# Gated cross-attention followed by a top-4 mixture-of-experts feed-forward layer

A Trainium2 kernel in raw Bass, and a series of changes to it. Each change is traced through the code, then its result is given.

A first phase handles the four batches: ACT, DVE, PE and Pool form the sparse gates and the router logits, and Pool scatters token slots to DRAM. DVE then writes `tile_tab`, whose columns give each 128-row tile its slot offset, its expert's half of `w` and the weight chunks to split during that tile. In the tile loop, unrolled by four, ACT loads slots, rounds high parts and scales outputs, Pool gathers rows and adds results, PE transposes and multiplies, and DVE forms low parts and the gate. While one expert's tiles run from one half of `w`, ACT and DVE split the next expert's four chunks into the other half; half 1 lies on bytes that first-phase buffers also used. Counting semaphores order the engines; `y_ps` starts at 1 and gains 1 with each `down`.

## The inputs

The reference program's inputs, by name, type and shape:

~~~text
x: float32 [4, 512, 512]
ctx_512: float32 [4, 512, 128]
L0_xattn_Wq: float32 [128, 128]
L0_xattn_Wk: float32 [128, 128]
L0_xattn_gamma_raw: float32 []
L0_ffn_router_weight: float32 [16, 512]
L0_ffn_router_bias: float32 [16]
L0_ffn_gate_up_proj: float32 [16, 512, 1024]
L0_ffn_gate_up_proj_bias: float32 [16, 1024]
L0_ffn_down_proj: float32 [16, 512, 512]
L0_ffn_down_proj_bias: float32 [16, 512]
~~~

## The kernel

This version passes the check below. Parts that the changes do not touch are left out, as marked.

~~~python
import concourse.bass as bass
from concourse import mybir
from contextlib import ExitStack
P = 128
NB, N, H = 4, 512, 512
C = 128
HEADS = 4
E, TOP_K, D = 16, 4, 512
RT = N // P
NT = NB * RT
TOKENS = NB * N
HC = H // P
KEEP = max(1, int(N * 0.3))
SIM_SCALE = 1.0 / ((C // HEADS) ** 0.5 * HEADS)
ALPHA, LIMIT = 1.702, 7.0
EPS = 1e-5
NEG = -3.0e38
GAINS = (0.8, 0.7, 0.6, 0.5, 0.4, 0.3)
QUANTILE, DENSITY = 0.54, 0.345
AIM = KEEP - 4.5
BIG = 2.0 ** 100
UNROLL = 4
TILES = -(-(TOKENS * TOP_K // P + E - 1) // UNROLL) * UNROLL
SLOTS = E * TOKENS
GU = 2 * D
WIDE = GU + H
TABLE = TILES + 4
LAPS = TILES // UNROLL
AT_ONCE = 2
def xattn_moe_kernel(nc, x, ctx_in, wq, wk, gamma_raw, rw, rb, gup, gupb, dwn, dwnb, out):
    f32r = mybir.dt.float32r
    fp32, u32, i32 = mybir.dt.float32, mybir.dt.uint32, mybir.dt.int32
    ALU = mybir.AluOpType
    ACT = mybir.ActivationFunctionType
    AX = mybir.AxisListType
    x_v = x.rearrange("b (r p) h -> p (b r) h", p=P)
    ctx_v = ctx_in.rearrange("b (r p) c -> p (b r) c", p=P)
    out_v = out.rearrange("b n h -> (b n) h")
    gup_v = gup.rearrange("e (c p) d -> e p c d", p=P)
    dwn_v = dwn.rearrange("e (c p) h -> e p c h", p=P)
    xn_d = nc.dram_tensor("xn_rows", [TOKENS + P, H], fp32, kind="Internal").ap()
    acc_d = nc.dram_tensor("acc_rows", [TOKENS + P, H], fp32, kind="Internal").ap()
    slot_d = nc.dram_tensor("slot_rows", [SLOTS + P, 2], u32, kind="Internal").ap()
    ctx = ExitStack()
    with ctx:
        def sb(name, shape, dt=fp32):
            return ctx.enter_context(nc.sbuf_tensor(name, shape, dt))
        def sem(name):
            return ctx.enter_context(nc.semaphore(name))
        banks = [ctx.enter_context(nc.psum_tensor(f"bank{i}", [P, 512], fp32)) for i in range(2)]
        bank67 = [ctx.enter_context(nc.psum_tensor(f"bank{i}", [P, 512], fp32)) for i in range(2, 4)]
        psG = [ctx.enter_context(nc.psum_tensor(f"gate_up_ps{i}", [P, GU], fp32)) for i in range(2)]
# ... lines 53 to 58 left out
        ps_rank = ps_m[:, 64:64 + RT * E]
        ps_rw = ps_m[:, 128:128 + HC * E]
        ps_ok = ps_m[:, 256:256 + RT]
        ps_scT = ps_t[0][0:E, :]
        ps_x, ps_h = banks
        ps_y = bank67
        raw_w = sb("raw_w", [P, HC, WIDE])
        raw_b = sb("raw_b", [P, HC, GU // HC])
        bgu = sb("bgu", [P, 2, GU])
        gslot = sb("gslot", [P, UNROLL, 2], u32)
        aslot = sb("aslot", [P, UNROLL, 2], u32)
        ident = sb("ident", [P, P])
        tile_tab = sb("tile_tab", [1, 9, TABLE], i32)
        laps_tab = sb("laps_tab", [1, 1], i32)
        slot_i = sb("slot_i", [P, NT * TOP_K], u32)
        payload = sb("payload", [P, NT * TOP_K, 2], u32)
        at = -(-nc.sbuf_base // 64) * 64
        half_bytes = 2 * HC * WIDE * 4
        w = nc.alloc_sbuf_tensor_at("w", [P, 2, 2, HC, WIDE], f32r, offset=at)
        even_half = sb("even_half", [P, half_bytes // 4 + 16])
        free = [at + 2 * half_bytes]
        def tile_sb(name, shape, dt=fp32):
            n = 4
            for d in shape[1:]:
                n *= d
            t = nc.alloc_sbuf_tensor_at(name, shape, dt, offset=free[0])
            free[0] += -(-n // 64) * 64
            return t
# ... lines 87 to 98 left out
        rw_sb = sb("rw_sb", [E, H])
        rwT = sb("rwT", [P, HC * E])
        rb_sb = sb("rb_sb", [P, E])
        bd_sb = sb("bd_sb", [E, H])
# ... lines 103 to 105 left out
        slot0_e = sb("slot0_e", [P, E])
        token_id = sb("token_id", [P, NT], i32)
        gam = sb("gam", [P, 4])
        eps_c = sb("eps_c", [P, 1])
# ... lines 110 to 120 left out
        okf = sb("okf", [P, 1])
        oki = sb("oki", [P, 1], i32)
        guess = sb("guess", [P, RT])
        nguess = sb("nguess", [P, 2, RT])
# ... lines 125 to 131 left out
        A = sb("A", [P, RT, N])
        pads = (SLOTS + P) // P
        pad_i = A[:, 0, 0:pads].bitcast(i32)
        pad_rows = A[:].rearrange("p r n -> p (r n)")[:, N:N + 2 * pads].bitcast(i32).rearrange("p (a t) -> p a t", t=2)
        zero_rows = A[:, 3, :]
        x1 = sb("x1", [P, RT, N])
# ... lines 138 to 160 left out
        posk = sb("posk", [P, RT, TOP_K])
        base_out = x1
        cnt = sb("cnt", [1, E])
        jtab = sb("jtab", [1, E])
        til = sb("til", [1, E])
        cum = sb("cum", [1, 2, E])
        ttab = sb("ttab", [1, TABLE])
        alt = sb("alt", [1, E])
        flat_a, flat_x = A[0:1].rearrange("p r n -> p (r n)"), xn2T[0:1].rearrange("p r n -> p (r n)")
        cmp_t = flat_a[:, 0:TABLE * E].rearrange("p (t e) -> p t e", e=E)
        tf = flat_a[:, TABLE * E:TABLE * (E + 8)].rearrange("p (w t) -> p w t", w=8)
        cmp_w = flat_x[:, 0:TABLE * E].rearrange("p (t e) -> p t e", e=E)
        ncmp = flat_x[:, TABLE * E:TABLE * E + E * E].rearrange("p (t e) -> p t e", e=E)
        lapj = sb("lapj", [1, LAPS])
        S = {}
        for name in ("const_in", "ctx_in_s", "bias_in", "pad_out", "pool_c", "dve_c", "wT_ps", "wT_done", "gam_done",
                     "ctxT_ps", "ctxT_done", "q_ps", "k_ps", "qk_done", "s_ps", "s_done", "sig_done",
                     "a_done", "at_ps", "x1_done", "var1", "sd1", "aff1", "base_done", "var2", "sd2", "aff2",
                     "xn2_done", "xn2_out", "xt_ps", "xt_done", "logit_ps", "dl_done", "ex_done", "hot_done",
                     "rank_ps", "dense_done", "scT_ps", "scT_done", "bd_ps", "bo_done", "acc_out", "slots_done",
                     "payload_done", "scat", "chain", "cnt_ps", "table_done", "guess_done", "counted", "moved", "ok_done", "ok_ps",
                     "raw_in", "hi_done", "lo_done", "xT_ps", "xh_done", "xl_done", "gu_ps", "gu_read", "gc_done", "sg_done",
                     "h_done", "hT_ps", "hh_done", "hl_done", "y_ps", "y_done", "added",
                     "fin", "all_added", "achain", "pchain", "turn"):
            S[name] = sem(name)
        x_in = [sem(f"x_in{b}") for b in range(NB)]
        gslot_in = [sem(f"gslot_in{k}") for k in range(UNROLL)]
        aslot_in = [sem(f"aslot_in{k}") for k in range(UNROLL)]
        gathered = [sem(f"gathered{k}") for k in range(UNROLL)]
        def known(T, below=1):
            return isinstance(T, int) and T < below
        def entry(eng, row, T, lo, hi):
            cell = tile_tab[0:1, row, T:T + 1] if isinstance(T, int) else tile_tab[0:1, row, bass.ds(T, 1)]
            return eng.value_load(cell, min_val=lo, max_val=hi)
        def final_lap(eng):
            return eng.value_load(laps_tab[0:1, 0:1], min_val=TOKENS * TOP_K // P // UNROLL - 1, max_val=LAPS - 1)
        def slot_count(T, k):
            return 16 * ((T - k) // UNROLL + 1) if isinstance(T, int) else 4 * (T - k) + 16
        block = ctx.enter_context(nc.Block())
        @block.sync
        def _(sp):
# ... lines 202 to 214 left out
            def load_expert(e):
                gate_up, down, bias = (gup_v[e], dwn_v[e], gupb[e:e + 1, :]) if isinstance(e, int) else (
                    gup_v[bass.ds(e, 1)].rearrange("a p c d -> p (a c) d"),
                    dwn_v[bass.ds(e, 1)].rearrange("a p c d -> p (a c) d"), gupb[bass.ds(e, 1), :])
                sp.dma_start(raw_w[:, :, 0:GU], gate_up).then_inc(S["raw_in"], 16)
                sp.dma_start(raw_w[:, :, GU:WIDE], down).then_inc(S["raw_in"], 16)
                sp.dma_start(raw_b[:].rearrange("p c d -> p (c d)"), bias.broadcast_to([P, GU])).then_inc(S["raw_in"], 16)
            load_expert(0)
            for b in range(NB):
# ... lines 224 to 227 left out
                sp.dma_start(acc_d[rows, :].rearrange("(r p) h -> p r h", p=P), base_out[:]).then_inc(S["acc_out"], 16)
            with sp.Fori(1, E) as e:
                sp.wait_ge(S["lo_done"], HC * e)
                load_expert(e)
            sp.wait_ge(S["all_added"], 1)
# ... lines 233 to 235 left out
        def _(pool):
# ... lines 237 to 248 left out
            pool.iota(token_id[:], pattern=[[P, NT]], base=0, channel_multiplier=1).then_inc(c, 1)
            pool.iota(pad_i, pattern=[[1, (SLOTS + P) // P]], base=0, channel_multiplier=1).then_inc(c, 1)
            pool.iota(jtab[:], pattern=[[P, E]], base=0, channel_multiplier=0, **kw).then_inc(c, 1)
            pool.iota(ttab[:], pattern=[[1, TABLE]], base=0, channel_multiplier=0, **kw).then_inc(c, 1)
            pool.memset(alt[:], -1.0).then_inc(c, 1)
            pool.iota(lapj[:], pattern=[[UNROLL, LAPS]], base=0, channel_multiplier=0, **kw).then_inc(c, 1)
# ... lines 255 to 258 left out
            def link(ins):
                n[0] += 1
                ins.then_inc(S["pchain"], 1)
                pool.wait_ge(S["pchain"], n[0])
            scattered = [0]
            def scatter(batches, count):
                for k in range(scattered[0], min(scattered[0] + count, batches * RT * TOP_K)):
                    if k == 0:
                        pool.wait_ge(S["pad_out"], 48)
                    if k % (RT * TOP_K) == 0:
                        pool.wait_ge(S["payload_done"], k // (RT * TOP_K) + 1)
                    pool.indirect_dma_start(slot_d, bass.IndirectOffsetOnAxis(slot_i[:, k:k + 1], 0),
                                            payload[:, k, :], None).then_inc(S["scat"], 16)
                    scattered[0] += 1
            for b in range(NB):
                for it, gain in enumerate(GAINS):
                    for h in range(2):
                        rr = slice(2 * h, 2 * h + 2)
                        pool.wait_ge(S["counted"], RT * (len(GAINS) * b + it) + 2 * h + 2)
                        link(pool.tensor_scalar(step_u[:, h, 0:2], signs[:, b % 2, rr], float(N - 2 * AIM),
                                                -gain / 2, ALU.add, ALU.mult))
                        link(pool.tensor_tensor(step_u[:, h, 2:4], step_u[:, h, 0:2], slope[:, b % 2, rr], ALU.mult))
# ... lines 281 to 284 left out
                pool.wait_ge(S["raw_in"], 48)
                pool.tensor_copy(w[:, 0, 0, b, :], raw_w[:, b, :]).then_inc(S["hi_done"], 1)
                pool.tensor_copy(bgu[:, 0, b * (GU // HC):(b + 1) * (GU // HC)], raw_b[:, b, :])
                pool.wait_ge(S["hi_done"], b + 1)
                pool.tensor_tensor(w[:, 0, 1, b, :], raw_w[:, b, :], w[:, 0, 0, b, :].bitcast(fp32),
                                   ALU.subtract).then_inc(S["lo_done"], 1)
            scatter(NB, NT * TOP_K)
            pool.wait_ge(S["scat"], 16 * NT * TOP_K)
# ... lines 293 to 295 left out
            def gather(T, k):
                pool.wait_ge(gslot_in[k], slot_count(T, k))
                if not known(T, UNROLL):
                    pool.wait_ge(S["xT_ps"], T - UNROLL + 1)
                pool.sem_inc(S["turn"], 1)
                pool.indirect_dma_start(xg[:, k, :], None, xn_d,
                                        bass.IndirectOffsetOnAxis(gslot[:, k, 0:1], 0)).then_inc(gathered[k], 16)
            def add(T, k):
                pool.wait_ge(S["y_done"], T + 1)
                if not known(T):
                    pool.wait_ge(S["added"], 16 * T)
                pool.sem_inc(S["turn"], 1)
                pool.indirect_dma_start(acc_d, bass.IndirectOffsetOnAxis(aslot[:, k, 0:1], 0),
                                        yb[:, k % 2, :], None, compute_op=ALU.add).then_inc(S["added"], 16)
            def step(T, k):
                gather(T + 2, (k + 2) % UNROLL)
                if not known(T):
                    add(T - 1, (k - 1) % UNROLL)
            pool.wait_ge(S["table_done"], 1)
            final = final_lap(pool)
            gather(0, 0)
            gather(1, 1)
            for T in range(UNROLL):
                step(T, T)
            with pool.Fori(1, final + 1) as lap:
                for k in range(UNROLL):
                    step(UNROLL * lap + k, k)
            add(UNROLL * final + (UNROLL - 1), UNROLL - 1)
            pool.wait_ge(S["added"], 16 * UNROLL * final + 16 * UNROLL)
            pool.sem_inc(S["all_added"], 1)
            for k in range(2):
                pool.wait_ge(gathered[k], 16 * final + 32)
            pool.wait_ge(aslot_in[0], 16 * final + 32)
            pool.wait_ge(gslot_in[2], 16 * final + 32)
            pool.sem_inc(S["turn"], 1)
        @block.scalar
        def _(act):
            n = [0]
            def link(ins):
                n[0] += 1
                ins.then_inc(S["achain"], 1)
                act.wait_ge(S["achain"], n[0])
            act.wait_ge(S["const_in"], 96)
            nc.scalar.activation(gam[:, 1:2], gam[:, 0:1], ACT.Sigmoid).then_inc(S["gam_done"], 1)
            def front(b):
# ... lines 341 to 356 left out
            def search(b):
                act.wait_ge(S["var1"], b + 1)
                nc.scalar.activation(sd1[:], mv1[:, :, :, 1], ACT.Sqrt, bias=eps_c[:]).then_inc(S["sd1"], 1)
                act.wait_ge(S["guess_done"], b + 1)
                if b:
                    act.wait_ge(S["counted"], RT * len(GAINS) * b)
                for it in range(len(GAINS)):
                    for r in range(RT):
                        if it and r % 2 == 0:
                            act.wait_ge(S["moved"], 2 * (len(GAINS) * b + it - 1) + r // 2 + 1)
                        nc.scalar.activation(junk[:, r, :], sim[:, b % 2, r, :], ACT.Sign, bias=nguess[:, b % 2, r:r + 1],
                                             accum_out=signs[:, b % 2, r:r + 1]).then_inc(S["counted"], 1)
            def gates(b):
                if b:
                    act.wait_ge(S["x1_done"], RT * b)
                    act.wait_ge(S["at_ps"], RT * b)
                else:
                    act.wait_ge(S["pad_out"], 48)
                for r in range(RT):
                    nc.scalar.activation(A[:, r, :], sim[:, b % 2, r, :], ACT.Sigmoid, scale=SIM_SCALE).then_inc(S["sig_done"], 1)
                act.wait_ge(S["aff1"], b + 1)
                for r in range(RT):
                    nc.scalar.activation(x_sb[:, RT * b + r, :], x_sb[:, RT * b + r, :], ACT.Identity,
                                         bias=b1[:, r:r + 1], scale=s1[:, r:r + 1]).then_inc(S["base_done"], 1)
# ... lines 381 to 406 left out
                if b + 1 < NB:
                    search(b + 1)
                norm(b)
                if b + 1 < NB:
                    gates(b + 1)
                if b + 2 < NB:
                    front(b + 2)
            act.wait_ge(S["table_done"], 1)
            act.wait_ge(S["slots_done"], 1)
            act.wait_ge(S["acc_out"], 16 * NB)
            act.wait_ge(S["xn2_out"], 16 * NB)
            act.wait_ge(S["cnt_ps"], 1)
            def load_slots(T, k, buf, done, off=None):
                off = entry(act, 0, T, 0, SLOTS) if off is None else off
                act.dma_start(buf[:, k, :], slot_d[bass.ds(off, P), :]).then_inc(done[k], 16)
            def high_x(T, k):
                act.wait_ge(S["xT_ps"], T + 1)
                if not known(T, 2):
                    act.wait_ge(S["gu_ps"], T - 1)
                nc.scalar.copy(xh[:, k % 2, :], ps_x[:]).then_inc(S["xh_done"], 1)
            def high_h(T, k):
                act.wait_ge(S["hT_ps"], T + 1)
                if not known(T, 2):
                    act.wait_ge(S["y_ps"], T)
                nc.scalar.copy(hh[:, k % 2, :], ps_h[:]).then_inc(S["hh_done"], 1)
            def sigmoid(T, k):
                act.wait_ge(S["gc_done"], T + 1)
                if not known(T):
                    act.wait_ge(S["h_done"], T)
                nc.scalar.activation(sg[:], gc[:], ACT.Sigmoid, scale=ALPHA).then_inc(S["sg_done"], 1)
            def scale_y(T, k):
                act.wait_ge(aslot_in[k], slot_count(T, k))
                act.wait_ge(S["y_ps"], T + 2)
                if not known(T, 2):
                    act.wait_ge(S["added"], 16 * (T - 1))
                nc.scalar.mul(yb[:, k % 2, :], ps_y[k % 2][:],
                              aslot[:, k, 1:2].bitcast(fp32)).then_inc(S["y_done"], 1)
            def split_high(T, k):
                some, first, end = entry(act, 5, T, 0, 1), entry(act, 3, T, 0, HC - 1), entry(act, 4, T, 0, HC)
                buf, got, freed = entry(act, 6, T, 0, 1), entry(act, 7, T, 1, 48 * E), entry(act, 8, T, 1, TABLE)
                with act.If(some):
                    with act.Fori(first, end) as c:
                        act.wait_ge(S["raw_in"], got)
                        act.wait_ge(S["y_ps"], freed)
                        nc.scalar.copy(w[:, bass.ds(buf, 1), 0, bass.ds(c, 1), :].rearrange("p a c d -> p (a c d)"),
                                       raw_w[:, bass.ds(c, 1), :].rearrange("p c d -> p (c d)")).then_inc(S["hi_done"], 1)
            def step(T, k):
                load_slots(T + 3, (k + 3) % UNROLL, gslot, gslot_in)
                off = entry(act, 0, T + 1, 0, SLOTS)
                if not known(T):
                    high_h(T - 1, (k - 1) % UNROLL)
                high_x(T + 1, (k + 1) % UNROLL)
                sigmoid(T, k)
                split_high(T, k)
                if not known(T):
                    scale_y(T - 1, (k - 1) % UNROLL)
                if not known(T, 3):
                    act.wait_ge(S["added"], 16 * (T - 2))
                load_slots(T + 1, (k + 1) % UNROLL, aslot, aslot_in, off)
            final = final_lap(act)
            for T in range(3):
                load_slots(T, T, gslot, gslot_in)
            load_slots(0, 0, aslot, aslot_in)
            high_x(0, 0)
            for T in range(UNROLL):
                step(T, T)
            with act.Fori(1, final + 1) as lap:
                for k in range(UNROLL):
                    step(UNROLL * lap + k, k)
            high_h(UNROLL * final + (UNROLL - 1), UNROLL - 1)
            scale_y(UNROLL * final + (UNROLL - 1), UNROLL - 1)
        @block.tensor
        def _(pe):
            T_ = nc.tensor.transpose
            pe.wait_ge(S["pool_c"], 5)
            pe.wait_ge(S["const_in"], 96)
            T_(ps_k[:, 0:P], wq_sb[:], ident[:])
            T_(ps_k[:, P:2 * P], wk_sb[:], ident[:])
            for c in range(HC):
                last = T_(ps_rw[:, c * E:(c + 1) * E], rw_sb[:, c * P:(c + 1) * P], ident[0:E, 0:E])
            last.then_inc(S["wT_ps"], 1)
# ... lines 488 to 507 left out
            for b in range(NB):
# ... lines 509 to 523 left out
                for r in range(RT):
                    i = RT * b + r
                    pe.wait_ge(S["xn2_done"], i + 1)
                    if i >= 2:
                        pe.wait_ge(S["xt_done"], i - 1)
                    for c in range(HC):
                        last = T_(ps_t[r % 2][:, c * P:(c + 1) * P], xn2[:, r, c * P:(c + 1) * P], ident[:])
                    last.then_inc(S["xt_ps"], 1)
# ... lines 532 to 534 left out
                for r in range(RT):
                    for c in range(HC):
                        last = nc.tensor.matmul(ps_logit[:, r * E:(r + 1) * E], xn2T[:, r, c * P:(c + 1) * P],
                                                rwT[:, c * E:(c + 1) * E], start=(c == 0), stop=(c == HC - 1))
                last.then_inc(S["logit_ps"], 1)
                pe.wait_ge(S["hot_done"], b + 1)
# ... lines 541 to 557 left out
            pe.wait_ge(S["table_done"], 1)
            pe.sem_inc(S["y_ps"], 1)
            pe.wait_ge(S["bo_done"], NT)
            def tr_x(T, k):
                pe.wait_ge(gathered[k], slot_count(T, k))
                if not known(T):
                    pe.wait_ge(S["xl_done"], T)
                for c in range(HC):
                    last = T_(ps_x[:, c * P:(c + 1) * P], xg[:, k, c * P:(c + 1) * P], ident[:])
                last.then_inc(S["xT_ps"], 1)
            def tr_h(T, k):
                pe.wait_ge(S["h_done"], T + 1)
                if not known(T):
                    pe.wait_ge(S["hl_done"], T)
                for c in range(HC):
                    last = T_(ps_h[:, c * P:(c + 1) * P], hb[:, k % 2, c * P:(c + 1) * P], ident[:])
                last.then_inc(S["hT_ps"], 1)
            def product(out_ps, high, low, buf, cols):
                n_mm = 3 * HC
                m = 0
                for c in range(HC):
                    rows = slice(c * P, (c + 1) * P)
                    for lhs, part in ((high, 0), (high, 1), (low, 0)):
                        last = nc.tensor.matmul(out_ps, lhs[:, rows],
                                                w[:, bass.ds(buf, 1), part, c, cols].rearrange("p a d -> p (a d)"),
                                                start=(m == 0), stop=(m == n_mm - 1))
                        m += 1
                return last
            def gate_up(T, k, half, buf):
                cols = slice(half * 512, (half + 1) * 512)
                last = product(psG[k % 2][:, cols], xh[:, k % 2, :], xl[:, k % 2, :], buf, cols)
                if half:
                    last.then_inc(S["gu_ps"], 1)
            def down(T, k, buf):
                pe.wait_ge(S["hl_done"], T + 1)
                if not known(T, 2):
                    pe.wait_ge(S["y_done"], T - 1)
                product(ps_y[k % 2][:], hh[:, k % 2, :], hl[:, k % 2, :], buf, slice(GU, WIDE)).then_inc(S["y_ps"], 1)
            def step(T, k):
                buf, need = entry(pe, 1, T, 0, 1), entry(pe, 2, T, HC, HC * E)
                pe.wait_ge(S["lo_done"], need)
                pe.wait_ge(S["xl_done"], T + 1)
                if not known(T, 2):
                    pe.wait_ge(S["gu_read"], T - 1)
                gate_up(T, k, 0, buf)
                if not known(T):
                    tr_h(T - 1, (k - 1) % UNROLL)
                tr_x(T + 1, (k + 1) % UNROLL)
                gate_up(T, k, 1, buf)
                if not known(T):
                    down(T - 1, (k - 1) % UNROLL, entry(pe, 1, T - 1, 0, 1))
# ... lines 609 to 620 left out
        def _(dve):
            n = [0]
            V = nc.vector
            def link(ins):
                n[0] += 1
                ins.then_inc(S["chain"], 1)
                dve.wait_ge(S["chain"], n[0])
            def send(ins):
                n[0] += 1
                ins.then_inc(S["chain"], 1)
            def join():
                dve.wait_ge(S["chain"], n[0])
# ... lines 633 to 648 left out
            def prepare(b):
# ... lines 650 to 665 left out
                V.scalar_tensor_tensor(out=nguess[:, b % 2, :], in0=sd1[:, 0, :], scalar=-QUANTILE, in1=mv1[:, 0, :, 0],
                                       op0=ALU.mult, op1=ALU.subtract).then_inc(S["guess_done"], 1)
                link(V.reciprocal(rs[:], sd1[:, 1, :]))
                link(V.tensor_scalar(rs[:], rs[:], gam[:, 3:4], None, ALU.mult))
                link(V.tensor_tensor(b1[:], mv1[:, 1, :, 0], rs[:], ALU.mult))
                link(V.tensor_scalar(b1[:], b1[:], -1.0, None, ALU.mult))
                V.tensor_scalar(s1[:], rs[:], 1.0, None, ALU.add).then_inc(S["aff1"], 1)
            def thresholds(b):
                dve.wait_ge(S["moved"], 2 * len(GAINS) * (b + 1))
# ... lines 675 to 706 left out
            for b in range(NB):
# ... lines 708 to 739 left out
                link(V.tensor_tensor(b2[:], mv[:, :, 0], r2[:], ALU.mult))
                V.tensor_scalar(b2[:], b2[:], -1.0, None, ALU.mult).then_inc(S["aff2"], 1)
                dve.wait_ge(S["logit_ps"], b + 1)
                link(V.tensor_tensor(logit[:], ps_logit.rearrange("p (r e) -> p r e", e=E),
                                     rb_sb[:].unsqueeze(1).broadcast_to([P, RT, E]), ALU.add))
                for r in range(RT):
                    link(V.max(best[:, r, :], logit[:, r, :]))
                    link(V.max_index(best_i[:, r, :], best[:, r, :], logit[:, r, :]))
                V.tensor_tensor(dl[:], best[:, :, 0:TOP_K], best[:, :, 0:1].broadcast_to([P, RT, TOP_K]),
                                ALU.subtract).then_inc(S["dl_done"], 1)
                link(V.tensor_copy(ek[:], best_i[:, :, 0:TOP_K]))
                link(V.tensor_tensor(hot[:].rearrange("p r k e -> p (r k) e"),
# ... lines 752 to 788 left out
            link(V.tensor_reduce(til[:], ncmp, AX.X, ALU.add))
            link(V.tensor_scalar(til[:], til[:], 1.0, None, ALU.max))
            link(V.tensor_copy(cum[:, 0, :], til[:]))
            src = 0
            for s in (1, 2, 4, 8):
                link(V.tensor_tensor(cum[:, 1 - src, s:E], cum[:, src, s:E], cum[:, src, 0:E - s], ALU.add))
                link(V.tensor_copy(cum[:, 1 - src, 0:s], cum[:, src, 0:s]))
                src = 1 - src
            link(V.tensor_scalar(lapj[:], lapj[:], cum[:, src, E - 1:E], None, ALU.is_lt))
            link(V.tensor_reduce(tf[:, 0, 0:1], lapj[:], AX.X, ALU.add))
            link(V.tensor_scalar(laps_tab[:], tf[:, 0, 0:1], -1.0, None, ALU.add))
            link(V.tensor_tensor(cmp_t, ttab[:].unsqueeze(2).broadcast_to([1, TABLE, E]),
                                 cum[:, src, :].unsqueeze(1).broadcast_to([1, TABLE, E]), ALU.is_ge))
            link(V.tensor_reduce(tf[:, 0, :], cmp_t, AX.X, ALU.add))
            link(V.tensor_tensor(cmp_w, cmp_t, til[:].unsqueeze(1).broadcast_to([1, TABLE, E]), ALU.mult))
            link(V.tensor_reduce(tf[:, 1, :], cmp_w, AX.X, ALU.add))
            link(V.tensor_tensor(cmp_w, cmp_t, alt[:].unsqueeze(1).broadcast_to([1, TABLE, E]), ALU.mult))
            link(V.tensor_reduce(tf[:, 2, :], cmp_w, AX.X, ALU.add))
            link(V.tensor_tensor(tf[:, 3, :], ttab[:], tf[:, 1, :], ALU.subtract))
            link(V.tensor_scalar(tf[:, 3, :], tf[:, 3, :], float(P), None, ALU.mult))
            link(V.scalar_tensor_tensor(out=tf[:, 3, :], in0=tf[:, 0, :], scalar=float(TOKENS), in1=tf[:, 3, :],
                                        op0=ALU.mult, op1=ALU.add))
            link(V.tensor_scalar(tf[:, 3, :], tf[:, 3, :], float(SLOTS), None, ALU.min))
            tabs = lambda row: tf[:, row, 0:TABLE - 1]
            link(V.tensor_tensor(tabs(4), tf[:, 0, 1:TABLE], tabs(0), ALU.subtract))
            link(V.tensor_scalar(tabs(4), tabs(4), float(HC), None, ALU.mult))
            link(V.tensor_tensor(tabs(5), ttab[:, 0:TABLE - 1], tabs(1), ALU.subtract))
            link(V.tensor_scalar(tabs(5), tabs(5), float(AT_ONCE), None, ALU.mult))
            link(V.tensor_scalar(tabs(6), tabs(5), float(AT_ONCE), float(HC), ALU.add, ALU.min))
            link(V.tensor_tensor(tabs(6), tabs(6), tabs(4), ALU.max))
            link(V.tensor_scalar(tabs(5), tabs(5), float(HC), None, ALU.min))
            link(V.tensor_tensor(tabs(7), tabs(6), tabs(5), ALU.is_gt))
            link(V.tensor_scalar(tabs(4), tabs(0), float(E - 1), None, ALU.is_lt))
            link(V.tensor_tensor(tabs(7), tabs(7), tabs(4), ALU.mult))
            link(V.tensor_scalar(tabs(5), tabs(5), float(HC - 1), None, ALU.min))
            ints = lambda row: tile_tab[:, row, 0:TABLE - 1]
            link(V.tensor_copy(ints(0), tabs(3)))
            link(V.tensor_scalar(ints(8), tabs(1), 1.0, None, ALU.add))
            link(V.tensor_copy(ints(1), tabs(2)))
            link(V.tensor_scalar(tabs(0), tabs(0), float(E - 1), None, ALU.min))
            link(V.tensor_scalar(ints(2), tabs(0), 1.0, float(HC), ALU.add, ALU.mult))
            link(V.tensor_copy(ints(3), tabs(5)))
            link(V.tensor_copy(ints(4), tabs(6)))
            link(V.tensor_copy(ints(5), tabs(7)))
            link(V.tensor_scalar(ints(6), tabs(2), -1.0, 1.0, ALU.mult, ALU.add))
            link(V.tensor_scalar(tabs(0), tabs(0), 2.0, 48.0, ALU.add, ALU.mult))
            V.tensor_scalar(ints(7), tabs(0), float(48 * E), None, ALU.min).then_inc(S["table_done"], 1)
            dve.wait_ge(S["table_done"], 1)
            dve.wait_ge(S["slots_done"], 1)
            dve.wait_ge(S["acc_out"], 16 * NB)
            dve.wait_ge(S["xn2_out"], 16 * NB)
            c0 = n[0]
            def low_x(T, k):
                dve.wait_ge(S["xh_done"], T + 1)
                V.tensor_tensor(xl[:, k % 2, :], ps_x[:], xh[:, k % 2, :].bitcast(fp32),
                                ALU.subtract).then_inc(S["xl_done"], 1)
            def low_h(T, k):
                dve.wait_ge(S["hh_done"], T + 1)
                V.tensor_tensor(hl[:, k % 2, :], ps_h[:], hh[:, k % 2, :].bitcast(fp32),
                                ALU.subtract).then_inc(S["hl_done"], 1)
            def gate(T, k, buf):
                dve.wait_ge(S["gu_ps"], T + 1)
                V.tensor_tensor(gu[:], psG[k % 2][:], bgu[:, bass.ds(buf, 1), :].rearrange("p a d -> p (a d)"),
                                ALU.add).then_inc(S["gu_read"], 1)
                dve.wait_ge(S["gu_read"], T + 1)
                gv = gu[:].rearrange("p (d t) -> p t d", t=2)
                V.tensor_scalar(gc[:], gv[:, 0, :], LIMIT, None, ALU.min).then_inc(S["gc_done"], 1)
                V.tensor_scalar(uc[:], gv[:, 1, :], LIMIT, -LIMIT, ALU.min, ALU.max).then_inc(S["chain"], 1)
                dve.wait_ge(S["chain"], 2 * T + (c0 + 1))
                dve.wait_ge(S["gc_done"], T + 1)
                V.scalar_tensor_tensor(out=h1[:], in0=uc[:], scalar=1.0, in1=gc[:], op0=ALU.add,
                                       op1=ALU.mult).then_inc(S["chain"], 1)
                dve.wait_ge(S["chain"], 2 * T + (c0 + 2))
                dve.wait_ge(S["sg_done"], T + 1)
                if not known(T, 2):
                    dve.wait_ge(S["hT_ps"], T - 1)
                V.tensor_tensor(hb[:, k % 2, :], h1[:], sg[:], ALU.mult).then_inc(S["h_done"], 1)
            def split_low(T, k):
                some, first, end = entry(dve, 5, T, 0, 1), entry(dve, 3, T, 0, HC - 1), entry(dve, 4, T, 0, HC)
                nbuf, need = entry(dve, 6, T, 0, 1), entry(dve, 2, T, HC, HC * E)
                with dve.If(some):
                    with dve.Fori(first, end) as c:
                        dve.wait_ge(S["hi_done"], need + c + 1)
                        bcols = bgu[:].rearrange("p a (c d) -> p a c d", c=HC)
                        V.tensor_copy(bcols[:, bass.ds(nbuf, 1), bass.ds(c, 1), :].rearrange("p a c d -> p (a c d)"),
                                      raw_b[:, bass.ds(c, 1), :].rearrange("p c d -> p (c d)"))
                        V.tensor_tensor(w[:, bass.ds(nbuf, 1), 1, bass.ds(c, 1), :].rearrange("p a c d -> p (a c d)"),
                                        raw_w[:, bass.ds(c, 1), :].rearrange("p c d -> p (c d)"),
                                        w[:, bass.ds(nbuf, 1), 0, bass.ds(c, 1), :].rearrange("p a c d -> p (a c d)").bitcast(fp32),
                                        ALU.subtract).then_inc(S["lo_done"], 1)
            def step(T, k):
                buf = entry(dve, 1, T, 0, 1)
                if not known(T):
                    low_h(T - 1, (k - 1) % UNROLL)
                low_x(T + 1, (k + 1) % UNROLL)
                gate(T, k, buf)
                split_low(T, k)
            final = final_lap(dve)
            low_x(0, 0)
            for T in range(UNROLL):
                step(T, T)
            with dve.Fori(1, final + 1) as lap:
                for k in range(UNROLL):
                    step(UNROLL * lap + k, k)
            low_h(UNROLL * final + (UNROLL - 1), UNROLL - 1)
_INS = ["x", "ctx_512", "L0_xattn_Wq", "L0_xattn_Wk", "L0_xattn_gamma_raw", "L0_ffn_router_weight",
        "L0_ffn_router_bias", "L0_ffn_gate_up_proj", "L0_ffn_gate_up_proj_bias", "L0_ffn_down_proj",
        "L0_ffn_down_proj_bias"]
_OUTS = [((4, 512, 512), "float32")]
def kernel(**inputs):
    import numpy as _np
    import concourse.bacc as _bacc
    from concourse import mybir as _mybir
    from concourse.bass_utils import run_bass_kernel_spmd as _run
    nc = _bacc.Bacc("TRN2", target_bir_lowering=False, num_devices=1)
    arrays, args = {}, []
    for name in _INS:
        a = _np.ascontiguousarray(_np.atleast_1d(_np.asarray(inputs[name])))
        arrays[f"in_{name}_dram"] = a
        args.append(nc.dram_tensor(f"in_{name}_dram", a.shape, _mybir.dt.from_np(a.dtype), kind="ExternalInput").ap())
    for i, (shape, dtype) in enumerate(_OUTS):
        dt = _mybir.dt.from_np(_np.dtype(dtype))
        args.append(nc.dram_tensor(f"out_{i}_dram", shape, dt, kind="ExternalOutput").ap())
# ... lines 912 to 915 left out
~~~

## The check

Each version is built for the chip and then run in the instruction-level simulator with its race detector on. The run must end, and the outputs must be finite and agree with the reference within bounds. A version can fail by a data race (a PSUM bank conflict among them), a semaphore race, a deadlock, NaN or inf, wrong values, a read of memory that it has not written, or a refusal by the build. The simulator fills memory that was never written with NaN and refuses most reads of bytes that still belong to an earlier tile.

## Change 1, to the kernel above

~~~diff
--- before.py
+++ after.py
@@ -443,11 +443,12 @@
                               aslot[:, k, 1:2].bitcast(fp32)).then_inc(S["y_done"], 1)
             def split_high(T, k):
                 some, first, end = entry(act, 5, T, 0, 1), entry(act, 3, T, 0, HC - 1), entry(act, 4, T, 0, HC)
-                buf, got, freed = entry(act, 6, T, 0, 1), entry(act, 7, T, 1, 48 * E), entry(act, 8, T, 1, TABLE)
+                buf, got = entry(act, 6, T, 0, 1), entry(act, 7, T, 1, 48 * E)
                 with act.If(some):
                     with act.Fori(first, end) as c:
                         act.wait_ge(S["raw_in"], got)
-                        act.wait_ge(S["y_ps"], freed)
+                        if not known(T):
+                            act.wait_ge(S["y_ps"], T + 1)
                         nc.scalar.copy(w[:, bass.ds(buf, 1), 0, bass.ds(c, 1), :].rearrange("p a c d -> p (a c d)"),
                                        raw_w[:, bass.ds(c, 1), :].rearrange("p c d -> p (c d)")).then_inc(S["hi_done"], 1)
             def step(T, k):
~~~

In `split_high`, the wait on `y_ps` for the table value `freed` is replaced by a wait for `T + 1`, which is left out when `T` is 0. Two things are to be checked: whether `y_ps` can reach `T + 1` without anything that `act` issues after `split_high(T, k)`, and whether at `T` 0 every earlier access to the bytes of `w` being written is ordered before the copy.

`y_ps` starts at 1 through `pe.sem_inc(S["y_ps"], 1)` and gains 1 per `down`, so `T + 1` means that `down(0)` to `down(T - 1)` have ended. `down(T - 1)` needs `hl_done` at `T`, from `low_h(T - 1)` after `high_h(T - 1)`, and `y_done` at `T - 2`, from `scale_y(T - 3)`. ACT issues both before `split_high(T, k)`. `sigmoid(T, k)`, also earlier, has waited through `gc_done` for `gate_up(T, k, 1, buf)`, which directly precedes `down(T - 1)`. The count is reached, and it is never below `freed`, the expert's first tile plus 1.

At `T` 0, `tabs(2)` is 0, so `buf` is 1 and the copy writes the half that `even_half` does not reserve. ACT has waited for `table_done`, which ends DVE's linked chain, and for `acc_out` and `xn2_out` at 64. `sigmoid(0, 0)` has waited, through `gate`, for `gu_ps` at 1, a matmul after all first-phase PE work; the Trainium skill's "TensorE: Matmul & The Clock Gate" states that matmuls complete in program order. Pool's gathers feeding that matmul follow its `scat` wait of 1024. Every earlier access is ordered.

Verdict: it passes the check.

Result: the version passed the check.

## Change 2, to the kernel above

~~~diff
--- before.py
+++ after.py
@@ -466,7 +466,8 @@
             final = final_lap(act)
             for T in range(3):
                 load_slots(T, T, gslot, gslot_in)
-            load_slots(0, 0, aslot, aslot_in)
+            for T in range(2):
+                load_slots(T, T, aslot, aslot_in)
             high_x(0, 0)
             for T in range(UNROLL):
                 step(T, T)
~~~

The ACT prologue now loads `aslot` for tiles 0 and 1 instead of tile 0 alone, while `step` still loads tile `T + 1`. Two things are to be checked: whether each `aslot_in[k]` count matches `slot_count` for the tile that `scale_y` waits on, and whether no load writes an `aslot` entry that `scale_y` or `add` may still be reading.

The prologue now issues `load_slots(1, 1, aslot, aslot_in)`. `step(0, 0)` still ends with `load_slots(T + 1, (k + 1) % UNROLL, aslot, aslot_in, off)`, which at `T` 0 is tile 1 into entry 1 again. `aslot_in[1]` thus gets 32 for tile 1, whose `slot_count` is 16. Tile 5 waits for 32, a value reached without its own load, so `scale_y` for tile 5 is no longer held until its slots land.

Between the two loads of entry 1, ACT waits for `xT_ps`, `gc_done` and, inside `split_high`, `raw_in` and `y_ps`; the `added` wait is skipped because `known(T, 3)` holds. None of these shows that the first load has landed, and no line between the two waits for `aslot_in[1]`. The Trainium skill's "DMA: Bandwidth & Descriptors" states that two DMAs on one queue and engine are not ordered; the ordering to rely on is a wait on the first one's completion semaphore. Two writes of the same `aslot` bytes are in flight unordered.

This double write comes in the first step, before tile 5's wait. Both copies carry equal bytes, so on a chip any harm would come from the shifted count, not from the values written.

Verdict: it fails with a data race.

Result: the version failed with a data race.

~~~text
RaceCondition: Single-core race (core 0)
WRITE(aslot) without proper synchronization with prior op WRITE(aslot) that updates aslot_in1 to 16, but this WRITE only waited on aslot_in1 >= 0. Both are SDMA packets (numbered per (queue, engine) ring, over the whole run, in the order their producers registered them): prior is packets on HWDGE queue of Activation (qActDynamicHW) engines 0,1,2,3,4,5,6,7,8,9,10,11,12,13,14,15 (#4 on engine 0); current is packets on HWDGE queue of Activation (qActDynamicHW) engines 0,1,2,3,4,5,6,7,8,9,10,11,12,13,14,15 (#6 on engine 0): same ring (engine 0), but no packet from #4 up to (not including) #6 carri [cut]
[cut]
~~~

## Change 3, to the kernel above

~~~diff
--- before.py
+++ after.py
@@ -68,7 +68,7 @@
         gslot = sb("gslot", [P, UNROLL, 2], u32)
         aslot = sb("aslot", [P, UNROLL, 2], u32)
         ident = sb("ident", [P, P])
-        tile_tab = sb("tile_tab", [1, 9, TABLE], i32)
+        tile_tab = sb("tile_tab", [1, 10, TABLE], i32)
         laps_tab = sb("laps_tab", [1, 1], i32)
         slot_i = sb("slot_i", [P, NT * TOP_K], u32)
         payload = sb("payload", [P, NT * TOP_K, 2], u32)
@@ -170,6 +170,7 @@
         cmp_t = flat_a[:, 0:TABLE * E].rearrange("p (t e) -> p t e", e=E)
         tf = flat_a[:, TABLE * E:TABLE * (E + 8)].rearrange("p (w t) -> p w t", w=8)
         cmp_w = flat_x[:, 0:TABLE * E].rearrange("p (t e) -> p t e", e=E)
+        more_f = flat_x[:, TABLE * E + E * E:TABLE * (E + 1) + E * E]
         ncmp = flat_x[:, TABLE * E:TABLE * E + E * E].rearrange("p (t e) -> p t e", e=E)
         lapj = sb("lapj", [1, LAPS])
         S = {}
@@ -456,8 +457,8 @@
                 if not known(T):
                     high_h(T - 1, (k - 1) % UNROLL)
                 high_x(T + 1, (k + 1) % UNROLL)
+                split_high(T, k)
                 sigmoid(T, k)
-                split_high(T, k)
                 if not known(T):
                     scale_y(T - 1, (k - 1) % UNROLL)
                 if not known(T, 3):
@@ -814,12 +815,16 @@
             link(V.tensor_scalar(tabs(4), tabs(4), float(HC), None, ALU.mult))
             link(V.tensor_tensor(tabs(5), ttab[:, 0:TABLE - 1], tabs(1), ALU.subtract))
             link(V.tensor_scalar(tabs(5), tabs(5), float(AT_ONCE), None, ALU.mult))
-            link(V.tensor_scalar(tabs(6), tabs(5), float(AT_ONCE), float(HC), ALU.add, ALU.min))
+            link(V.tensor_scalar(tabs(6), tabs(5), float(HC), None, ALU.min))
+            link(V.tensor_scalar(tabs(5), tabs(5), -float(AT_ONCE), 0.0, ALU.add, ALU.max))
             link(V.tensor_tensor(tabs(6), tabs(6), tabs(4), ALU.max))
             link(V.tensor_scalar(tabs(5), tabs(5), float(HC), None, ALU.min))
             link(V.tensor_tensor(tabs(7), tabs(6), tabs(5), ALU.is_gt))
             link(V.tensor_scalar(tabs(4), tabs(0), float(E - 1), None, ALU.is_lt))
             link(V.tensor_tensor(tabs(7), tabs(7), tabs(4), ALU.mult))
+            link(V.scalar_tensor_tensor(out=more_f[:, 0:TABLE - 1], in0=tabs(5), scalar=1.0, in1=tabs(6),
+                                        op0=ALU.add, op1=ALU.is_lt))
+            link(V.tensor_tensor(tile_tab[:, 9, 0:TABLE - 1], more_f[:, 0:TABLE - 1], tabs(4), ALU.mult))
             link(V.tensor_scalar(tabs(5), tabs(5), float(HC - 1), None, ALU.min))
             ints = lambda row: tile_tab[:, row, 0:TABLE - 1]
             link(V.tensor_copy(ints(0), tabs(3)))
~~~

The chunk schedule starts one tile later, ACT runs `split_high` before `sigmoid`, and DVE computes a new row 9 through `more_f`, with `split_low` left as it was after `gate`. Two things are to be checked: whether `split_high` can finish its waits before `sigmoid(T, k)` without needing `gate(T, k, buf)`, and whether rows 3, 4 and 5 have ACT and DVE split each chunk exactly once.

`split_high(T, k)` waits for `raw_in` at `got` and `y_ps` at `freed`, the expert's first tile f plus 1. For `T` above f, `scale_y(f - 1)` has already awaited that count in ACT's step f, or f is 0 and PE's `sem_inc` gave it. Only a one-tile expert has work at `T` = f, and then `down(T - 1)` is needed. PE reaches it with `h_done` at `T` from `gate(T - 1)`, `hl_done` at `T` from `low_h(T - 1)`, which DVE issues before `gate(T)`, and `gu_read` at `T - 1`. `raw_in` needs only chunks split for the current expert. So `sigmoid(T, k)` follows and `gate` gets `sg_done`. At `T` 0, ACT has waited for `table_done`, `acc_out` and `xn2_out`, and `high_x(1, 1)` for `xT_ps` at 2, behind all first-phase PE work, so the first-phase users of half 1 of `w` have ended.

With j the index within the expert, row 3 is max(2j - 2, 0) and row 4 is min(2j, 4), or 4 on the last tile; row 3 is stored as at most 3. Tile 0 is empty, tile 1 takes 0 and 1, or 0 to 3 if it is the last, tile 2 takes 2 and 3; a sole tile takes 0 to 3, and row 5 is 0 for empty ranges. ACT and DVE loop over the same range, DVE after `gate` on `hi_done`. Row 9 has no reader, and `more_f` ends at element 1683 of 2048, clear of `ncmp`.

Verdict: it passes the check.

Result: the version passed the check.
